# A change to a kernel

A Trainium2 kernel in raw Bass. Each change is traced through the code before it is run; then its result is given, and at the end why.

## The inputs

From the reference program:

~~~python
kernel_name = 'mk_gnn_preln_d2_gnn_r16_b816f7'
~~~

The reference program's inputs, by name, type and shape:

~~~text
x: float32 [6250, 128]
src: int32 [206250]
dst: int32 [206250]
L0_gnn_W_enc: float32 [128, 128]
L0_gnn_b_enc: float32 [128]
L0_gnn_msg_W1: float32 [2, 128, 256]
L0_gnn_msg_b1: float32 [2, 128]
L0_gnn_msg_W2: float32 [2, 128, 128]
L0_gnn_msg_b2: float32 [2, 128]
L0_gnn_upd_W: float32 [2, 128, 256]
L0_gnn_upd_b: float32 [2, 128]
L0_gnn_ln_g: float32 [2, 128]
L0_gnn_ln_b: float32 [2, 128]
L0_gnn_W_out: float32 [128, 128]
L0_gnn_b_out: float32 [128]
L1_gnn_Wl: float32 [3, 128, 128]
L1_gnn_bl: float32 [3, 128]
L1_gnn_Wr: float32 [3, 128, 128]
~~~

## The kernel

This version passes the check below. Parts that the changes do not touch are left out, as marked.

~~~python
from contextlib import ExitStack
import concourse.bass as bass
from concourse import mybir
F32 = mybir.dt.float32
BF16 = mybir.dt.bfloat16
I32 = mybir.dt.int32
F32R = mybir.dt.float32r
ALU = mybir.AluOpType
ACT = mybir.ActivationFunctionType
AX = mybir.AxisListType.X
N = 6250
E = 206250
D = 128
P = 125
NT = N // P
ET = E // P
PAIRS = ET // 2
L0 = 2
L1 = 3
EPS = 1e-5
PARTS = 3
ROW = PARTS * D
W = D + 1
CELL = 128
GROUP = 4
PAIRED = NT // 2
BODY = 2 * NT // GROUP
FIRST = [0, NT // GROUP]
LAST = [(NT - 1) // GROUP, BODY - 1]
RING = 5
KEPT = 10
KEPT_BUFFERS = 5
UNIT = 5
UNIT_RING = 4
UNITS = 2 * NT // UNIT
WIDE = 112
SAMPLE = 33
RG = 4
RK = 10
COLS = RG * RK
WIN = 128 * RK
GW = 32
KS = (NT + 3) // 4
HALVES = [list(range(0, 6)), list(range(6, KS))]
SPARE = KS - 1
SPARE_J = 3
FULL = NT // 4
VISIT = [len(ks) for ks in HALVES]
SLOT = [0, 1, 2, 0, 1, 2, 3]
CELL_RING = 4
LEAD = 8
PAY = 30
KW = 14
TURNED = 2 * KS * RG
FOLD = NT // 4 * 2
MAGIC = 1.5 * 2.0 ** 23
assert ET % SAMPLE == 0 and BODY % RING == 0 and 4 * FULL + 2 == NT and KS == FULL + 1
assert NT * P == N and ET * P == E and NT % 2 == 0 and ET % 2 == 0
ENC, MSG, UPD_H, UPD_M, OUT, LIN_L, LIN_R = 0, 1, 5, 7, 9, 10, 13
NW = 16
B_ENC, B_1, B_UPD, LN_G, LN_B, B_OUT, B_LIN = 0, 1, 3, 5, 7, 9, 10
NB = 13
LOADS = NW + 2 * L0 + NB
STAGES = ["enc", "ab0", "upd0", "ab1", "upd1", "out", "lin0", "lin1", "lin2"]
PB = 5
STAGE0 = {name: PB + NT * k for k, name in enumerate(STAGES)}
SPLITS = ["ab0", "ab1"]
EDGE = ["ab0", "ab1", "lin0", "lin1", "lin2"]
AGG_STAGES = ["upd0", "upd1", "lin0", "lin1", "lin2"]
TB = 10
NB_LOOPS = NT // TB
assert NB_LOOPS * TB == NT and TB % 2 == 0 and TB % PB == 0
class Steps:
    def __init__(self, eng, sem):
        self.eng, self.sem, self.base, self.k, self.i, self.per = eng, sem, 0, 0, None, 0
    def now(self):
        return self.base + self.k if self.i is None else self.i * self.per + (self.base + self.k)
    def did(self, ins):
        ins.then_inc(self.sem, 1)
        self.k += 1
        return self.now()
    def after(self, value):
        self.eng.wait_ge(self.sem, value)
    def last(self):
        self.after(self.now())
    def enter(self, i, per):
        self.base, self.k, self.i, self.per = self.base + self.k, 0, i, per
    def leave(self, times):
        assert self.k == self.per, (self.k, self.per)
        self.base, self.k, self.i = self.base + times * self.per, 0, None
def build(nc, x, src, dst, W_enc, b_enc, msg_W1, msg_b1, msg_W2, msg_b2, upd_W, upd_b, ln_g, ln_b,
          W_out, b_out, Wl, bl, Wr, out):
    with ExitStack() as ctx:
        def sb(name, shape, dt=F32):
            return ctx.enter_context(nc.sbuf_tensor(name, shape, dt))
        def sem(name):
            return ctx.enter_context(nc.semaphore(name))
        table_dram = [nc.dram_tensor(f"table_{n}", [N, ROW], BF16, kind="Internal").ap() for n in "ab"]
        sums_dram = [nc.dram_tensor(f"sums_{u}", [N + P, W], F32, kind="Internal").ap() for u in range(2)]
        rows_dram = nc.dram_tensor("rows_of_h", [N, D], F32, kind="Internal").ap()
        cells_dram = nc.dram_tensor("cells_kept", [PAIRED, 128, 2 * NT * 126], BF16, kind="Internal").ap()
        slots_dram = nc.dram_tensor("slots_turned", [NT + 2, 2, KS, RG * CELL], BF16, kind="Internal").ap()
        regroup_dram = nc.dram_tensor("slots_regrouped", [128, 2, RG, NT * KS], BF16, kind="Internal").ap()
        stack_dram = nc.dram_tensor("rows_stacked", [NT, PARTS, GW, RG, D], BF16, kind="Internal").ap()
        Hf = sb("Hf", [128, (NT + 1) * D])
        Hs = Hf[0:P, :].rearrange("p (t d) -> p t d", d=D)
        H = Hs[:, 1:NT + 1, :]
        AGGf = sb("AGGf", [128, (NT + 1) * W])
        AGGs = AGGf[0:P, :].rearrange("p (t d) -> p t d", d=W)
        AGG = AGGs[:, 1:NT + 1, :]
        selfs = sb("selfs", [128, NT + 1])
        half = NT * ROW // 2
        tab_at = (nc.sbuf_base + 31) // 32 * 32
        tabf = sb("tabf", [128, 2 * half])
        tabr = nc.alloc_sbuf_tensor_at("tabr", [128, NT * 2 * D], F32R, offset=tab_at)
        TABR = tabr[0:P, :].rearrange("p (t c d) -> p t c d", t=NT, c=2)
        TAB = tabf[0:P, :].bitcast(BF16).rearrange("p (n t c d) -> p n t c d", n=2, t=NT, c=PARTS)
        wnat = tabf[:, 0:(NW + L0) * D].rearrange("p (w d) -> p w d", d=D)
        regroup = tabf[:, half:half + RG * (NT + 1) * KS].bitcast(BF16).rearrange("p (a j t k) -> p a j t k", a=2, j=RG, k=KS)
        AGG1 = tabf[0:P, 0:NT * W].rearrange("p (t d) -> p t d", d=W)
        X = tabf[0:P, NT * 2 * D:NT * 3 * D].rearrange("p (t d) -> p t d", d=D)
# ... lines 122 to 128 left out
        before = sb("before", [P, P])
# ... lines 130 to 145 left out
        junk = sb("junk", [P, 1])
        zrow = sb("zrow", [P, W])
        to_slots = sb("to_slots", [128, RG, NT + 1, KS], BF16)
        row32 = sb("row32", [96, 1])
# ... lines 150 to 161 left out
        STAGE_WORDS = PB * 2 * D * 4 + 4 * 128
# ... lines 163 to 165 left out
        KEPT_END = (STAGE_WORDS + KEPT_BUFFERS * kept_words + 7) // 8 * 8
# ... lines 167 to 171 left out
            def carve(shape, dt=F32):
                n = 1
                for k in shape[1:]:
                    n *= k
                size = (n + 1) // 2 if dt == BF16 else n
                a = memory[0:shape[0], at[0]:at[0] + size]
                at[0] += size
                assert at[0] <= words, (at[0], words)
                if dt != F32:
                    a = a.bitcast(dt)[:, 0:n]
                dims = " ".join(f"d{k}" for k in range(1, len(shape)))
                return a.rearrange(f"p ({dims}) -> p {dims}", **{f"d{k}": shape[k] for k in range(1, len(shape))})
# ... lines 184 to 201 left out
        wsel = carve([P, 2, 2])
        rows = carve([P, 2, 2, PARTS, D], BF16)
        part = carve([P, 2, 2, D])
        msum = carve([P, 2, W])
# ... lines 206 to 210 left out
        msgs = carve([128, CELL_RING, RG, W + 1])
        cur = carve([96, 2, RG, D], BF16)
        ovrows = carve([128, PARTS, D], BF16)
        curS = carve([128, 2, VISIT[1], RG], BF16)
        carve = carver(tabf[:, half:2 * half], half)
        slist = [[carve([128, 2, 4 * RG * CELL], BF16) for _ in range(2)] for _ in range(2)]
# ... lines 217 to 276 left out
        psum = ctx.enter_context(nc.psum_tensor("psum", [128, 8, 512], F32))
# ... lines 278 to 302 left out
        s_hi = sem("high_part_ready")
# ... lines 304 to 350 left out
        f_pad = sem("cells_spare_stack_rows_cleared")
# ... lines 352 to 361 left out
        f_stack = sem("cells_stack_stored")
        f_table = sem("cells_source_rows_stored")
        f_list = [[sem(f"cells_slot_list_loaded{w}_{n}") for n in range(2)] for w in range(2)]
        f_cur = [sem(f"cells_stack_loaded{n}") for n in range(2)]
# ... lines 366 to 369 left out
        f_gat = sem("cells_rows_gathered")
# ... lines 371 to 394 left out
        def rows_of_x(dram, sbuf):
            by_row = dram.rearrange("(t p) d -> p t d", p=P)
            return [(by_row[a:b], sbuf[a:b]) for a, b in ((0, WIDE), (WIDE, P))]
        def hold(eng, name, s, value):
            eng.wait_ge(s, value)
            eng.sem_inc(gate[name], 1)
        def load_flag(eng):
            eng.wait_ge(o_flag, 1)
            return eng.value_load(missingi[0:1, 0:1], min_val=0, max_val=1)
        def edge_sp(sp, k, miss):
            with sp.If(miss < 1):
                cells_sp(sp, k) if k < L0 else linear_sp(sp, k - L0)
            with sp.If(miss > 0):
                general_sp(sp, k)
        def edge_pool(pool, k, miss):
            with pool.If(miss < 1):
                cells_pool(pool, k) if k < L0 else linear_pool(pool, k - L0)
            with pool.If(miss > 0):
                general_pool(pool, k)
        def edge_pe(pe, k, miss):
            with pe.If(miss < 1):
                cells_pe(pe, k) if k < L0 else linear_pe(pe, k - L0)
            with pe.If(miss > 0):
                general_pe(pe, k)
        def edge_act(act, k, miss):
            with act.If(miss < 1):
                cells_act(act, k) if k < L0 else linear_act(act, k - L0)
            with act.If(miss > 0):
                general_act(act, k)
        def edge_dve(dve, step, k, miss):
            with dve.If(miss < 1):
                cells_dve(dve, k) if k < L0 else counts_dve(dve, k - L0)
            with dve.If(miss > 0):
                general_dve(dve, step, k)
        def pairs(a):
            return a.rearrange("p c (n e) -> p c n e", e=2)
        def columns(numbers, width, count):
            a = numbers[:, 0:width].rearrange("p (o n e) -> p o n e", o=1, e=2)
            return a.to_broadcast([128, count, width // 2, 2])
        def along(values, width):
            c = values.shape[1]
            return values.rearrange("p c (o e) -> p c o e", o=1).to_broadcast([128, c, width // 2, 2])
        def twice(a):
            return a.rearrange("p (t o) -> p t o", o=1).to_broadcast([128, COLS, 2])
        def sort_sp(sp):
            sp.dma_start(dstl, dst.rearrange("(p t) -> p t", p=P)).then_inc(o_dst, 16)
            sp.wait_ge(o_lo, 1)
            def window(at, u):
                for g in range(RG):
                    start = sp.value_load(loi[0:1, at(g)], min_val=0, max_val=E - WIN)
                    for n, ends in enumerate((src, dst)):
                        sp.dma_start(win[:, u, n, g * RK:(g + 1) * RK], ends[bass.ds(start, WIN)].rearrange("(p t) -> p t", p=128)
                                     ).then_inc(o_win[u], 16)
            for u in range(2):
                window(lambda g: slice(g * (NT + 2) + u, g * (NT + 2) + u + 1), u)
            with sp.Fori(0, NT // 2) as i:
                for u in range(2):
                    sp.wait_ge(o_read, i * 2 + (u + 3))
                    window(lambda g: bass.ds(i * 2 + (g * (NT + 2) + u + 2), 1), u)
            sp.wait_ge(o_over, 1)
            for n, held in enumerate((from_slots, to_slots)):
                for j in range(RG):
                    sp.dma_start(regroup_dram[:, n, j].rearrange("(g r) e -> r g e", g=RG),
                                 held[j * GW:(j + 1) * GW, :, 0:NT].rearrange("r g t k -> r g (t k)")).then_inc(o_move, 16)
            for g in range(RG):
                sp.dma_start(ovidx[g * GW:(g + 1) * GW], ovint[SPARE_J * GW:(SPARE_J + 1) * GW, g, :]).then_inc(o_spread, 16)
# ... lines 461 to 503 left out
            def overflow(n, u):
                pe.wait_ge(o_ov, n + 3)
                pe.wait_ge(o_slot, n + 2)
                at = psOver.rearrange("p (g k) -> p g k", g=RG)
                beyond = over[:, u].rearrange("p (g k) -> p g k", g=RG)
                pe.matmul(at, below_bf[:], otot[:, u].rearrange("p (g o) -> p g o", o=1).to_broadcast([128, RG, RK]), start=True, stop=False)
                for k in range(RK - 1):
                    m = pe.matmul(at[:, :, k + 1:RK], ident_bf[:], beyond[:, :, k:k + 1].to_broadcast([128, RG, RK - 1 - k]),
                                  start=False, stop=k == RK - 2)
                m.then_inc(o_ovr, 1)
            def fill(n, u):
                pe.wait_ge(o_slot, n + 3)
                pe.wait_ge(o_S, n + 2)
                for t in range(COLS):
                    g = t // RK
                    m = pe.matmul(psSlot[:, g * PAY:(g + 1) * PAY], one_slot[:, t, :], payload[:, u, t, :], start=t == 0, stop=t == COLS - 1,
                                  skip_group_check=True)
                m.then_inc(o_perm, 1)
            def turn(n, u):
                pe.wait_ge(o_S, n + 3)
                pe.wait_ge(o_ST, n + 3)
                pe.transpose(psTurn[0:TURNED, 0:CELL // 2].bitcast(BF16), Sb[:, u].rearrange("p a k g -> p (a k g)"), ident_bf[:]
                             ).then_inc(o_turn, 1)
# ... lines 527 to 540 left out
            def totals(n, u):
                act.wait_ge(o_tot, n + 3)
                act.wait_ge(o_rank, n + 2)
                act.copy(rtot[:, u], psTot[:, 0:RG * NT].rearrange("p (g c) -> p g c", g=RG)).then_inc(o_totc, 1)
            def copy_ranks(n, u):
                act.wait_ge(o_rank, n + 3)
                act.wait_ge(o_prod, n + 1)
                act.copy(ranks_bf[:, u], psRank).then_inc(o_rkc, 1)
            def store(n, u, at):
                act.wait_ge(o_turn, n + 4)
                act.wait_ge(o_store[u], at[1])
                act.copy(STb[:, u, :], psTurn[0:TURNED, 0:CELL // 2].bitcast(BF16)).then_inc(o_ST, 1)
                act.wait_ge(o_ST, n + 4)
                act.dma_start(slots_dram[at[0]].rearrange("o a k (g e) -> (o a k g) e", g=RG), STb[:, u, :]).then_inc(o_store[u], 16)
# ... lines 555 to 575 left out
        def sort_dve(dve):
# ... lines 577 to 581 left out
            for g in range(RG):
                step.did(dve.scalar_tensor_tensor(out=less, in0=samp.rearrange("p (o t) -> p o t", o=1).to_broadcast(grid), scalar=float(g * GW),
                                                  in1=tilec[0:P, 0, :].rearrange("p (t o) -> p t o", o=1).to_broadcast(grid),
                                                  op0=ALU.subtract, op1=ALU.is_lt))
                step.last()
# ... lines 587 to 592 left out
            dve.tensor_scalar(loi[:], lo[:], 0.0, float(E - WIN), ALU.max, ALU.min).then_inc(o_lo, 1)
            def find_cells(n, u, loaded, tile):
                dve.wait_ge(o_win[u], loaded)
                a = step.did(dve.tensor_scalar(node[:, u], win[:, u], 1.0, None, ALU.add))
# ... lines 597 to 600 left out
                a = step.did(dve.tensor_scalar(t[0], fr, 1.0 / P, -((P + 1) / 2) / P, ALU.mult, ALU.add))
                b = step.did(dve.tensor_scalar(local[:, u], to, tilec[:, 0, tile], None, ALU.subtract))
                step.did(dve.tensor_tensor(loops[:, u], fr, to, ALU.is_equal))
                step.after(a)
# ... lines 605 to 661 left out
            def find_slots(n, u):
                dve.wait_ge(o_ovr, n + 3)
                a = step.did(dve.scalar_tensor_tensor(out=oslot, in0=psOver, scalar=float(SPARE_J * GW + 1), in1=over[:, u], op0=ALU.add, op1=ALU.mult))
                step.after(a)
                a = step.did(dve.tensor_tensor(slot1[:, u], twice(slot0[:, u]), twice(oslot), ALU.add))
                step.after(a)
                dve.wait_ge(o_perm, n + 2)
                dve.tensor_tensor(pairs(one_slot), columns(col1, CELL, COLS), along(slot1[:, u], CELL), ALU.is_equal).then_inc(o_slot, 1)
            for u in range(2):
                find_cells(u, u, 2 * RG * 16, slice(u, u + 1))
            with dve.Fori(0, NT // 2) as i:
                step.enter(i, 2 * (14 + 15 + 2))
# ... lines 674 to 678 left out
            dve.wait_ge(o_S, NT + 2)
            spare = slice(SPARE_J * GW, (SPARE_J + 1) * GW)
            step.did(dve.tensor_scalar(filled, to_slots[:, :, 0:NT].rearrange("p g t k -> p g (t k)"), 0.0, None, ALU.is_gt))
            step.did(dve.tensor_reduce(selfs[:, 1:NT + 1], extra4[:, :, :, 0], AX, ALU.add))
# ... lines 683 to 694 left out
        def group_done(i, k, pos, extra=0):
            return i * BODY + (BODY + k * (PAIRED * BODY + extra) + pos + 1)
        def before_it(i, k, pos, buffers, extra=0):
            at = pos % BODY
            last = at - buffers if at >= buffers else max(q for q in range(BODY) if q % buffers == at) - BODY
            return group_done(i, k, pos - at + last, extra)
        def cell(pos, c):
            return divmod(pos % BODY * GROUP + c, NT)
        def add_parts(i, k, u):
            return i * 4 + (k * (4 * PAIRED + 2) + (2 if u == 0 else 0) + 1)
        def part_sums(u, p, width):
            return psA[u][0:P, p * D:p * D + width].rearrange("p (o d) -> p o d", o=1)
        def visit_base(kk, extra=0):
            return LEAD + sum(NT * VISIT[q % 2] + extra for q in range(kk))
        def visit_done(i, kk, pos, extra=0):
            return i * VISIT[kk % 2] + (visit_base(kk, extra) + pos + 1)
        def before_visit(i, kk, pos, extra=0):
            n = VISIT[kk % 2]
            at, tile = pos % n, pos // n
            back = n - 3 if at < 3 else 3 if at < 6 else n
            return visit_done(i, kk, tile * n + at - back, extra)
        def part_of(at):
            return 0 if at < 3 else 1
        def part_end(kk, half):
            return 2 if half == 0 else VISIT[kk % 2] - 1
        def part_sums(u, p, width):
            return psA[u][0:P, p * D:p * D + width].rearrange("p (o d) -> p o d", o=1)
        def cells_sp(sp, l):
            for c in range(NB_LOOPS):
                sp.wait_ge(s_tE, STAGE0[EDGE[l]] + (c + 1) * TB)
                if l or c:
                    sp.wait_ge(f_stack, 64 * (NB_LOOPS * l + c))
                for g in range(RG):
                    n = min(GW, P - g * GW)
                    sp.dma_start(stack_dram[c * TB:(c + 1) * TB, :, 0:n, g, :].rearrange("t p i d -> i (t p) d"),
                                 TAB[g * GW:g * GW + n, 1, c * TB:(c + 1) * TB].rearrange("i t p d -> i (t p) d")).then_inc(f_stack, 16)
            for u in range(2):
                sp.wait_ge(o_store[u], 16 + 16 * (NT // 2 + 2 * u))
            sp.wait_ge(f_stack, 64 * NB_LOOPS * (l + 1))
            for h in range(2):
                kk = 2 * l + h
                n = VISIT[h]
                def lists(w, half, at, free):
                    sp.wait_ge(f_toN, free)
                    k0 = HALVES[h][3 * half]
                    k1 = HALVES[h][part_end(kk, half)] + 1
                    for a, rows in ((0, 128), (1, 96)):
                        sp.dma_start(slist[w][half][0:rows, a, 0:(k1 - k0) * RG * CELL], slots_dram[at, a, k0:k1, :]
                                     .rearrange("o k e -> o (k e)").to_broadcast([rows, (k1 - k0) * RG * CELL])).then_inc(f_list[w][half], 16)
                def stack(half, at, free):
                    sp.wait_ge(f_gat, free)
                    sp.dma_start(cur[:, half].rearrange("q g d -> q (g d)"), stack_dram[at].rearrange("o p i g d -> (o p i) (g d)")
                                 ).then_inc(f_cur[half], 16)
                for half in range(2):
                    lists(0, half, slice(1, 2), visit_base(kk, 3))
                sp.wait_ge(f_gat, visit_base(kk, 2))
                with sp.Fori(0, NT // 2) as i:
                    for w in range(2):
                        for half in range(2):
                            end = part_end(kk, half)
                            stack(half, bass.ds(i * 2 + w, 1), i * (2 * n) + visit_done(w - 1, kk, end, 2))
                            lists(1 - w, half, bass.ds(i * 2 + (w + 2), 1), i * (2 * n) + visit_done(w - 1, kk, end, 3))
                    if h == 0:
                        both = bass.ds(i * 2, 2)
                        sp.dma_start(table_dram[0].rearrange("(t p) d -> p t d", p=P)[:, both, :],
                                     TAB[:, 0, both].rearrange("p t c d -> p t (c d)")).then_inc(f_table, 16)
                stack(0, slice(NT - 1, NT), visit_done(NT - 1, kk, 2, 2))
                sp.wait_ge(f_list[0][1], 32 * (kk + 1) * (NT // 2 + 1))
        def cells_pool(pool, l):
            hold(pool, "pool", s_tE, STAGE0[EDGE[l]] + NT)
            pool.memset(msgs[:, :, :, D:W], 1.0).then_inc(f_one, 1)
            hold(pool, "pool", f_one, l + 1)
            if l == 0:
                hold(pool, "pool", o_spread, 16 * RG)
            for h in range(2):
                kk = 2 * l + h
                n, ks = VISIT[h], HALVES[h]
                def own_slots(tile, u, free):
                    hold(pool, "pool", f_toE, free)
                    pool.tensor_copy(curS[:, u, 0:n, :], to_slots[:, :, tile, ks[0]:ks[-1] + 1].rearrange("p g o k -> p (o k) g")).then_inc(f_own, 1)
                def far_rows(i, w):
                    t = i * 2 + w
                    hold(pool, "pool", f_gat, i * (2 * n) + visit_done(w - 1, kk, n - 1, 2))
                    pool.tensor_copy(ovcur[:, 0:1], ovidx[:, bass.ds(t, 1)]).then_inc(f_ovi, 1)
                    hold(pool, "pool", f_ovi, t + (l * NT + 1))
                    pool.indirect_dma_start(ovrows.rearrange("p c d -> p (c d)"), None, table_dram[0],
                                            bass.IndirectOffsetOnAxis(ap=ovcur[:, 0:1], axis=0)).then_inc(f_over, 16)
                if h:
                    hold(pool, "pool", f_table, 16 * PAIRED * (l + 1))
                own_slots(slice(0, 1), 0, visit_base(kk, 1))
                with pool.Fori(0, NT // 2) as i:
                    for w in range(2):
                        if h:
                            far_rows(i, w)
                        own_slots(bass.ds(i * 2 + (w + 1), 1), 1 - w, i * (2 * n) + visit_done(w - 1, kk, n - 1, 1))
        def cells_pe(pe, l):
            for h in range(2):
                kk = 2 * l + h
                n, ks = VISIT[h], HALVES[h]
                def gather(i, pos):
                    at, tile = pos % n, pos // n
                    if at in (0, 3):
                        half = part_of(at)
                        pe.wait_ge(f_cur[half], i * 16 + (kk * (NT + 1 - half) + tile + 1) * 16)
                    pe.wait_ge(f_toN, visit_done(i, kk, pos, 3))
                    pe.wait_ge(f_msg, before_visit(i, kk, pos))
                    if ks[at] == SPARE:
                        pe.wait_ge(f_over, i * 16 + (l * NT + tile + 1) * 16)
                    b, k = SLOT[at], ks[at]
                    for g in range(RG):
                        for p in range(PARTS):
                            for j in range(RG):
                                q = j * GW
                                s = 4 * k + j
                                if s < NT:
                                    fr, rows = toN[:, b, g * CELL + q:g * CELL + q + GW], TAB[:, 0, s, p, :]
                                elif j == SPARE_J:
                                    fr, rows = ident_bf[:, g * GW:(g + 1) * GW], ovrows[:, p, :]
                                else:
# ... lines 814 to 816 left out
                        for j in range(RG):
                            q = j * GW
                            m = pe.matmul(psCell[b][q:q + GW, g * D:(g + 1) * D], toB[:, b, g * CELL + q:g * CELL + q + GW], cur[:, part_of(at), g, :],
                                          start=g == 0 and 4 * k + j >= NT and j != SPARE_J, stop=True,
                                          tile_position=(0, q), skip_group_check=True)
                    m.then_inc(f_gat, 1)
                def scatter(i, pos):
                    pe.wait_ge(f_toE, visit_done(i, kk, pos, 1))
                    pe.wait_ge(f_msg, visit_done(i, kk, pos))
                    half = part_of(pos)
                    first = pos in (0, 3)
                    if first:
                        pe.wait_ge(f_add[half], i + (kk * (NT + half) + 1 + half))
                    for g in range(RG):
                        q = g * GW
                        m = pe.matmul(psA[half][q:q + GW, 0:W], toE[:, SLOT[pos], g, :], msgs[:, SLOT[pos], g, 0:W], start=first,
                                      stop=pos == part_end(kk, half), tile_position=(0, q), skip_group_check=True)
                    m.then_inc(f_sca, 1)
                pe.wait_ge(f_msg, visit_base(kk))
                for pos in range(2):
                    gather(0, pos)
                with pe.Fori(0, NT) as i:
                    for pos in range(n):
                        gather(i, pos + 2)
                        scatter(i, pos)
        def cells_act(act, l):
            for h in range(2):
                kk = 2 * l + h
                act.wait_ge(f_sca, visit_base(kk))
                with act.Fori(0, NT) as i:
                    for pos in range(VISIT[h]):
                        act.wait_ge(f_gat, visit_done(i, kk, pos, 2))
                        act.wait_ge(f_sca, before_visit(i, kk, pos))
                        act.activation(msgs[:, SLOT[pos], :, 0:D], psCell[SLOT[pos]].rearrange("p (c d) -> p c d", d=D), ACT.Relu
                                       ).then_inc(f_msg, 1)
        def cells_dve(dve, l):
            for h in range(2):
                kk = 2 * l + h
                n = VISIT[h]
                def by_node(i, w, pos):
                    at, tile = pos % n, w + pos // n
                    v, half = tile % 2, part_of(at)
                    if at in (0, 3):
                        dve.wait_ge(f_list[v][half], i * 32 + 32 * (kk * (NT // 2 + 1 - v) + tile // 2 + 1))
                    dve.wait_ge(f_gat, i * (2 * n) + before_visit(w, kk, pos, 2))
                    c = (at - 3 * half) * RG * CELL
                    span = slice(c, c + RG * CELL)
                    dve.tensor_scalar(toN[:, SLOT[at]], slist[v][half][0:P, 0, span], row1[0:P, :], None, ALU.is_equal)
                    dve.tensor_scalar(toB[:, SLOT[at]], slist[v][half][0:96, 1, span], row32[:], None, ALU.is_equal).then_inc(f_toN, 1)
                def by_slot(i, w, pos):
                    at, tile = pos % n, w + pos // n
                    if at == 0:
                        dve.wait_ge(f_own, i * 2 + (kk * (NT + 1) + tile + 1))
                    dve.wait_ge(f_sca, i * (2 * n) + before_visit(w, kk, pos))
                    dve.tensor_tensor(toE[:, SLOT[at]], col1[:, 0:GW].rearrange("p (o e) -> p o e", o=1).to_broadcast([128, RG, GW]),
                                      curS[:, tile % 2, at, :].rearrange("p (g o) -> p g o", o=1).to_broadcast([128, RG, GW]),
                                      ALU.is_equal).then_inc(f_toE, 1)
                def sums(half, at, done, before):
                    hold(dve, "dve", f_sca, done)
                    hold(dve, "dve", f_add[1 - half], before)
                    dve.tensor_tensor(AGGs[:, at, :], AGGs[:, at, :], part_sums(half, 0, W), ALU.add).then_inc(f_add[half], 1)
                dve.wait_ge(f_gat, visit_base(kk, 2))
                for pos in range(3):
                    by_node(0, 0, pos)
                dve.wait_ge(f_sca, visit_base(kk))
                by_slot(0, 0, 0)
                with dve.Fori(0, NT // 2) as i:
                    for w in range(2):
                        for pos in range(n):
                            by_node(i, w, pos + 3)
                            by_slot(i, w, pos + 1)
                            if pos == 2:
                                sums(1, bass.ds(i * 2 + w, 1), i * (2 * n) + visit_done(w - 1, kk, n - 1), i * 2 + (kk * NT + w + 1))
                            if pos == 5:
                                sums(0, bass.ds(i * 2 + (w + 1), 1), i * (2 * n) + visit_done(w, kk, 2), i * 2 + (kk * (NT + 1) + w + 2))
                sums(1, slice(NT, NT + 1), visit_done(NT - 1, kk, n - 1), (kk + 1) * NT + 1)
            dve.wait_ge(f_add[1], 1 + 2 * (l + 1) * (NT + 1))
            dve.wait_ge(f_add[0], 1 + 2 * (l + 1) * NT)
            dve.sem_inc(s_agg, 1)
        def kept_chunk(i, l, c):
            return i * (UNITS // 2) + ((l - 1) * PAIRED * (UNITS // 2) + c)
        def linear_sp(sp, l):
            if l == 0:
                with sp.Fori(0, PAIRED) as i:
                    for pos in range(BODY):
                        sp.wait_ge(l_Cc, group_done(i, 0, pos))
                        sp.dma_start(cells_dram[bass.ds(i, 1), :, pos * GROUP * 126:(pos + 1) * GROUP * 126].rearrange("o p e -> (o p) e"),
                                     cells[:, pos % RING].rearrange("p c e -> p (c e)")).then_inc(l_keep[pos % RING], 16)
                for kept_slot in l_keep:
                    sp.wait_ge(kept_slot, 16 + 16 * (PAIRED * BODY // RING))
                return
            with sp.Fori(0, PAIRED) as i:
# ... lines 909 to 913 left out
        def widen(eng, copy, i, l, q):
            c, e = divmod(q, 2)
            rounds = UNITS // 2 // KEPT_BUFFERS
            eng.wait_ge(l_load[c % KEPT_BUFFERS], i * (16 * rounds) + (16 * ((l - 1) * PAIRED * rounds + c // KEPT_BUFFERS + 1)))
            eng.wait_ge(l_unit, i * UNITS + ((l - 1) * PAIRED * UNITS + q + 1))
            held = kept[c % KEPT_BUFFERS][0:P, e * UNIT * 126:(e + 1) * UNIT * 126]
            copy(cells_r[:, q % UNIT_RING], held.rearrange("p (c e) -> p c e", c=UNIT)).then_inc(l_cast[e], 1)
        def linear_pool(pool, l):
            def own_slots(tile, u):
                at = u * NT
                for a in range(2):
                    pool.tensor_copy(curS2[:, at:at + 4 * FULL, a, :].rearrange("p (k j) e -> p k j e", j=RG),
                                     regroup[:, a, :, tile, 0:FULL].rearrange("p j o k -> p k j o").to_broadcast([128, FULL, RG, 2]))
                    o = pool.tensor_copy(curS2[:, at + 4 * FULL:at + NT, a, :], regroup[:, a, 0:2, tile, FULL].to_broadcast([128, 2, 2]))
                o.then_inc(l_own, 1)
            def far_rows(i, u):
                hold(pool, "pool", l_ovd[u], i + (l * PAIRED + 1))
                pool.tensor_copy(ovcur[:, u:u + 1], ovidx[:, bass.ds(i * 2 + u, 1)]).then_inc(l_ovi, 1)
                hold(pool, "pool", l_ovi, i * 2 + (l * NT + u + 1))
                pool.indirect_dma_start(ovrow[:, u, :], None, rows_dram, bass.IndirectOffsetOnAxis(ap=ovcur[:, u:u + 1], axis=0)
                                        ).then_inc(l_ovr[u], 16)
            if l == 0:
# ... lines 936 to 941 left out
                hold(pool, "pool", s_tab, (l + 1) * NB_LOOPS)
                own_slots(slice(0, 1), 0)
            hold(pool, "pool", h_rows, 32 * NB_LOOPS * (l + 1))
            with pool.Fori(0, PAIRED) as i:
# ... lines 946 to 956 left out
            def count(i, pos):
                b = pos % BODY % RING
                pe.wait_ge(l_from, group_done(i, l, pos, 2))
                pe.wait_ge(l_Cc, before_it(i, l, pos, RING))
                for c in range(GROUP):
                    m = pe.matmul(psMsg[b][0:P, c * P:(c + 1) * P], oneE[:, b, c, 0, 0:P], oneE[:, b, c, 1, 0:P],
                                  start=True, stop=True, skip_group_check=True)
                m.then_inc(l_C, 1)
            def far_total(i, u):
                pe.wait_ge(l_ovr[u], i * 16 + 16 * (l * PAIRED + 1))
                pe.wait_ge(l_ovo[u], i + (l * PAIRED + 1))
                pe.matmul(psA[u][0:P, 0:D], ovone[:, u, 0:P], ovrow[:, u, :], start=False, stop=False, skip_group_check=True).then_inc(l_ovd[u], 1)
# ... lines 969 to 981 left out
            def total_kept(i, q):
                c, e = divmod(q, 2)
                pe.wait_ge(l_cast[e], i * (UNITS // 2) + ((l - 1) * PAIRED * (UNITS // 2) + c + KEPT_BUFFERS + 1))
                u, first = divmod(q * UNIT, NT)
                if first == 0:
                    pe.wait_ge(l_agg, i * 2 + (l * (NT + 1) + u + 2))
                if first + UNIT == NT:
                    far_total(i, u)
                for k in range(UNIT):
                    m = pe.matmul(psA[u][0:P, 0:2 * D], cells_r[:, q % UNIT_RING, k, 0:P], TABR[:, first + k].rearrange("p c d -> p (c d)"),
                                  start=first + k == 0, stop=first + k == NT - 1, skip_group_check=True)
                m.then_inc(l_unit, 1)
# ... lines 994 to 1020 left out
            def onehots(i, pos):
                for u in range(2):
                    if pos == FIRST[u]:
                        dve.wait_ge(l_own, i * 2 + (l * (NT + 1) + u + 1))
                dve.wait_ge(l_C, before_it(i, l, pos, RING, 2))
                for a, numbers in enumerate((col1, colg)):
                    o = dve.tensor_tensor(pairs(oneE[:, pos % RING, :, a, :]), columns(numbers, 126, GROUP),
                                          along(curS2[:, pos * GROUP:(pos + 1) * GROUP, a, :], 126), ALU.is_equal)
                o.then_inc(l_from, 1)
            def far_onehots(i, u):
                hold(dve, "dve", l_ovd[u], i + (l * PAIRED + 1))
                dve.tensor_scalar(ovone[:, u, :], colg[:], ovto[:, bass.ds(i * 2 + u, 1)], None, ALU.is_equal).then_inc(l_ovo[u], 1)
            def sums(i, at, u, pos):
                hold(dve, "dve", l_sum, group_done(i, l, pos))
                add = add_parts(i, l, u)
                dve.scalar_tensor_tensor(out=AGGs[:, at, 0:D], in0=Hs[:, at, :], scalar=selfs[0:P, at], in1=part_sums(u, 2, D),
                                         op0=ALU.mult, op1=ALU.add).then_inc(l_add, 1)
                hold(dve, "dve", l_add, add)
                dve.tensor_tensor(AGGs[:, at, 0:D], AGGs[:, at, 0:D], part_sums(u, 1, D), ALU.add).then_inc(l_add, 1)
                hold(dve, "dve", l_add, add + 1)
                dve.tensor_tensor(AGGs[:, at, 0:D], AGGs[:, at, 0:D], part_sums(u, 0, D), ALU.add).then_inc(l_agg, 1)
            def sums_kept(i, at, u, q):
                hold(dve, "dve", l_unit, i * UNITS + ((l - 1) * PAIRED * UNITS + q + 1 + UNIT_RING))
                dve.scalar_tensor_tensor(out=AGGs[:, at, 0:D], in0=Hs[:, at, :], scalar=selfs[0:P, at], in1=part_sums(u, 1, D),
                                         op0=ALU.mult, op1=ALU.add).then_inc(l_add, 1)
                hold(dve, "dve", l_add, i * 2 + (4 * PAIRED + 2 + (l - 1) * (NT + 1) + (1 if u == 0 else 0) + 1))
                dve.tensor_tensor(AGGs[:, at, 0:D], AGGs[:, at, 0:D], part_sums(u, 0, D), ALU.add).then_inc(l_agg, 1)
# ... lines 1048 to 1099 left out
        def staged(name):
            return STAGE0[name] + 2 * STAGES.index(name)
        def stage_pool(pool, name, ready, value, source=H):
            base = staged(name)
            hold(pool, "pool", s_tT, base)
            hold(pool, "pool", ready, value)
            with pool.Fori(0, NB_LOOPS) as i:
                for t in range(TB):
                    hold(pool, "pool", s_tT, i * TB + (base + t + 1 - PB))
                    pool.tensor_copy(tile_in[:, t % PB, 0, :], source[:, bass.ds(i * TB + t, 1), :]).then_inc(s_in, 1)
            hold(pool, "pool", s_in, base + NT)
            pool.sem_inc(s_in, 2)
        def general_pool(pool, k):
# ... lines 1113 to 1119 left out
            for u in range(2):
                pool.dma_start(sums_dram[u][N:N + P, :], zrow[:]).then_inc(g_add[k][u], 16)
            tables = 2 if k < L0 else 1
            done = 2 * PAIRS * k + 2
# ... lines 1124 to 1147 left out
            def turn(i, t):
                u = t % 2
                pe.wait_ge(s_in, i * TB + (base_in + t + 1))
                m = pe.transpose(psT[u][:, 0:P], tile_in[:, t % PB, 0, :], ident[0:P, 0:P])
                if name in AGG_STAGES:
                    pe.wait_ge(s_agg_in, i * TB + (AGG_STAGES.index(name) * (NT + 1) + t + 1))
                    m = pe.transpose(psT[u][:, 128:128 + P], tile_in[:, t % PB, 1, :], ident[0:P, 0:P])
                m.then_inc(s_tT, 1)
            def multiply(i, t):
                u = t % 2
                pe.wait_ge(s_tC, i * TB + (base + t + 1))
                pe.wait_ge(used, i * TB + (base_used + t + 1 - PB))
                for n, (which, rhs, at, stop) in enumerate(products):
                    start = n == 0 or products[n - 1][3]
                    m = pe.matmul(psO[t % PB][0:P, at:at + rhs.shape[1]], hT[:, u, which, 0:P], rhs, start=start, stop=stop)
                m.then_inc(s_tO, 1)
# ... lines 1164 to 1170 left out
        def general_pe(pe, k):
            done = 2 * PAIRS * k + 2
            with pe.Fori(0, PAIRS) as i:
                for u in range(2):
                    pe.wait_ge(g_drep, i * 2 + (u - 1 + done))
                    pe.wait_ge(g_same, i * 2 + done)
                    pe.transpose(psD[u][0:P, 0:P], drep[:, u, :], ident[0:P, 0:P]).then_inc(g_dT, 1)
                for u in range(2):
                    pe.wait_ge(g_same, i * 2 + (u + 1 + done))
                    pe.wait_ge(g_msg, i * 2 + (u + 1 + done))
                    pe.wait_ge(g_cp, i * 2 + done)
                    pe.matmul(psM[u][0:P, 0:W], same[:, u, :], msg[:, u, :], start=True, stop=True).then_inc(g_sum, 1)
        def norm_act(act, n):
            act.wait_ge(s_var, n + 1)
            act.activation(std[:], var[:], ACT.Sqrt, bias=eps[:]).then_inc(s_std, 1)
# ... lines 1186 to 1195 left out
                def copy(t):
                    act.wait_ge(s_tT, i * TB + (base_in + t + 1))
                    act.wait_ge(s_tO, i * TB + (base + t - 1))
                    act.copy(hT[:, t % 2, 0:n, 0:P], psT[t % 2][:, 0:n * 128].rearrange("k (n p) -> k n p", n=n)[:, :, 0:P]
                             ).then_inc(s_tC, 1)
                def high(t):
                    hold(act, "act", s_raw, i * TB + (PB + t + 1 + split * NT))
                    act.copy(TAB[:, :, bass.ds(i * TB + t, 1), 0, :], raw[:, t % PB].rearrange("p n (o d) -> p n o d", o=1)).then_inc(s_hi, 1)
                def middle(t):
                    hold(act, "act", s_rest, i * TB + (t + 1 + split * NT))
                    act.copy(TAB[:, :, bass.ds(i * TB + t, 1), 1, :], rest[:, t % PB].rearrange("p n (o d) -> p n o d", o=1)).then_inc(s_mid, 1)
                def stage(t):
                    act.copy(tile_in[:, t % PB, 1, :], AGG[:, bass.ds(i * TB + t, 1), 0:D]).then_inc(s_agg_in, 1)
# ... lines 1209 to 1229 left out
        def general_act(act, k):
            done = 2 * PAIRS * k + 2
            with act.Fori(0, PAIRS) as i:
                for u in range(2):
                    act.wait_ge(g_sum, i * 2 + (u + 1 + done))
                    act.wait_ge(g_add[k][u], i * 16 + 16)
                    act.copy(msum[:, u, :], psM[u][0:P, 0:W]).then_inc(g_cp, 1)
        def norm_dve(dve, step, n, source, to, l=None):
# ... lines 1238 to 1255 left out
            if l is not None:
                step.last()
                step.did(dve.tensor_tensor(to, to, bias[:, LN_G + l:LN_G + l + 1, :].to_broadcast(per_tile), ALU.mult))
                step.last()
                dve.tensor_tensor(to, to, bias[:, LN_B + l:LN_B + l + 1, :].to_broadcast(per_tile), ALU.add).then_inc(s_h, 1)
        def split_dve(dve, l):
            base, done = STAGE0[f"ab{l}"], l * NT
# ... lines 1263 to 1285 left out
        def update_dve(dve, step, l):
            base = STAGE0[f"upd{l}"]
            with dve.Fori(0, NB_LOOPS) as i:
                step.enter(i, 4 * TB)
                now = {}
                for t in range(TB + 3):
# ... lines 1292 to 1301 left out
                    if 2 <= t <= TB + 1:
                        r = t - 2
                        tile = H[:, bass.ds(i * TB + r, 1), :]
                        hold(dve, "dve", s_dve, now[r, 1])
                        now[r, 2] = step.did(dve.tensor_tensor(tile, tmp[:, r % PB, 1:2, :], tile, ALU.add))
                    if t >= 3:
                        r = t - 3
# ... lines 1309 to 1311 left out
        def linear_dve(dve, step, l):
            base, last = STAGE0[f"lin{l}"], l == L1 - 1
            with dve.Fori(0, NB_LOOPS) as i:
                step.enter(i, (3 if last else 2) * TB)
                now = {}
                for t in range(TB + 3):
# ... lines 1318 to 1330 left out
                    if 2 <= t <= TB + 1 and last:
                        r = t - 2
                        hold(dve, "dve", s_dve, now[r, 1])
                        tile = X[:, bass.ds(i * TB + r, 1), :]
                        step.did(dve.tensor_tensor(tile, tile, raw[:, r % PB, 0:1, :], ALU.add))
                step.leave(NB_LOOPS)
            step.last()
            if last:
                dve.sem_inc(s_fin, 1)
        def store_rows(act, c):
            at = slice(c * TB, (c + 1) * TB)
            for a, b in ((0, WIDE), (WIDE, P)):
                act.dma_start(rows_dram.rearrange("(t p) d -> p t d", p=P)[a:b, at, :], H[a:b, at, :]).then_inc(h_rows, 16)
        def table_act(act, l):
# ... lines 1345 to 1351 left out
            for c in range(NB_LOOPS + 1):
# ... lines 1353 to 1356 left out
                if c >= 1:
                    at = slice((c - 1) * TB, c * TB)
                    act.wait_ge(s_rest, 2 * NT + l * NB_LOOPS + c)
                    act.copy(TAB[:, 0, at, 1, :], AGG[:, at, 0:D]).then_inc(s_mid, 1)
        def table_dve(dve, step, l):
            step.last()
            done = 2 * NT + l * NB_LOOPS
            if l:
                for c in range(NB_LOOPS + 1):
                    if c < NB_LOOPS:
                        at = slice(c * TB, (c + 1) * TB)
                        dve.tensor_scalar(H[:, at, :], H[:, at, :], 0.0, None, ALU.max).then_inc(s_relu, 1)
                    if c >= 1:
                        at = slice((c - 1) * TB, c * TB)
                        dve.wait_ge(s_relu, l * NB_LOOPS + c)
                        dve.wait_ge(s_hi, done + c)
                        dve.tensor_tensor(TABR[:, at, 1, :], H[:, at, :], TABR[:, at, 0, :].bitcast(F32), ALU.subtract).then_inc(s_tab, 1)
                return
            for c in range(NB_LOOPS + 2):
                if c < NB_LOOPS:
                    at = slice(c * TB, (c + 1) * TB)
                    dve.tensor_scalar(H[:, at, :], H[:, at, :], 0.0, None, ALU.max).then_inc(s_relu, 1)
                if 1 <= c <= NB_LOOPS:
                    at = slice((c - 1) * TB, c * TB)
                    dve.wait_ge(s_relu, l * NB_LOOPS + c)
                    dve.wait_ge(s_hi, done + c)
                    dve.tensor_tensor(AGG[:, at, 0:D], H[:, at, :], TAB[:, 0, at, 0, :], ALU.subtract).then_inc(s_rest, 1)
                if c >= 2:
                    at = slice((c - 2) * TB, (c - 1) * TB)
                    dve.wait_ge(s_rest, done + c - 1)
                    dve.wait_ge(s_mid, done + c - 1)
# ... lines 1388 to 1439 left out
        def _(sp):
# ... lines 1441 to 1446 left out
                          (wnat[:, UPD_H + l, :], upd_W[l, :, 0:D]),
                          (wnat[:, UPD_M + l, :], upd_W[l, :, D:2 * D]),
                          (wnat[:, NW + l, :], msg_W2[l]),
                          (b2col[:, l:l + 1], msg_b2[l].rearrange("(d o) -> d o", o=1))]
            for l in range(L1):
                loads += [(wnat[:, LIN_L + l, :], Wl[l]), (wnat[:, LIN_R + l, :], Wr[l])]
            rows_of = [b_enc] + [v[l] for v in (msg_b1, upd_b, ln_g, ln_b) for l in range(L0)] \
                + [b_out] + [bl[l] for l in range(L1)]
            for k, b in enumerate(rows_of):
                loads.append((bias[:, k, :], b.rearrange("(o d) -> o d", o=1).to_broadcast([P, D])))
            assert len(loads) == LOADS
            for to, fr in loads:
                sp.dma_start(to, fr).then_inc(s_w, 16)
            sp.wait_ge(s_const, 1)
            for p in range(PARTS):
                sp.dma_start(stack_dram[:, p, P % GW:GW, RG - 1, :], zrow[0:NT, 0:D // 2].bitcast(BF16).rearrange("t (o d) -> t o d", o=1)
                             .to_broadcast([NT, GW - P % GW, D])).then_inc(f_pad, 16)
            sort_sp(sp)
            sp.wait_ge(f_pad, 16 * PARTS)
            miss = load_flag(sp)
            for k in range(L0):
                edge_sp(sp, k, miss)
            sp.wait_ge(s_agg, L0)
            for fr, to in rows_of_x(x, X):
                sp.dma_start(to, fr).then_inc(s_x, 16)
            sp.wait_ge(o_move, 32 * RG)
            sp.dma_start(regroup[:, :, :, 0:NT, :].rearrange("p a j t k -> p (a j) (t k)"), regroup_dram.rearrange("p a j e -> p (a j) e")
                         ).then_inc(l_list, 16)
            for k in range(L0, L0 + L1):
                edge_sp(sp, k, miss)
            sp.wait_ge(s_fin, 1)
            for to, fr in rows_of_x(out, X):
                sp.dma_start(to, fr).then_inc(s_out, 16)
            sp.wait_ge(s_out, 32)
        @block.gpsimd
        def _(pool):
            pool.memset(ones[:], 1.0).then_inc(s_pset, 1)
            pool.memset(ident[:], 0.0).then_inc(s_pset, 1)
            pool.memset(zrow[:], 0.0).then_inc(s_pset, 1)
            pool.memset(eps[:], EPS).then_inc(s_pset, 1)
            pool.memset(abias[:], 0.0).then_inc(s_pset, 1)
# ... lines 1488 to 1516 left out
            for empty in (l_from, l_C, l_Cc, l_sum):
                pool.sem_inc(empty, BODY)
            for empty in (f_toN, f_toE, f_gat, f_msg, f_sca):
                pool.sem_inc(empty, LEAD)
            for empty in f_add + l_ovd:
# ... lines 1522 to 1598 left out
        def _(dve):
# ... lines 1600 to 1607 left out
            dve.wait_ge(s_const, 1)
            for b in range(PARTS):
                step.did(dve.tensor_scalar(row32[b * GW:(b + 1) * GW], row1[b * GW:(b + 1) * GW], float(b * GW), None, ALU.subtract))
            for g in range(RG):
                rows = slice(g * GW, (g + 1) * GW)
                step.did(dve.tensor_scalar(colg[rows, :], col1[rows, 0:126], float(g * GW), None, ALU.subtract))
            step.last()
# ... lines 1615 to 1666 left out
_INS = ["x", "src", "dst", "L0_gnn_W_enc", "L0_gnn_b_enc", "L0_gnn_msg_W1", "L0_gnn_msg_b1", "L0_gnn_msg_W2",
        "L0_gnn_msg_b2", "L0_gnn_upd_W", "L0_gnn_upd_b", "L0_gnn_ln_g", "L0_gnn_ln_b", "L0_gnn_W_out",
        "L0_gnn_b_out", "L1_gnn_Wl", "L1_gnn_bl", "L1_gnn_Wr"]
def kernel(**inputs):
# ... lines 1671 to 1675 left out
    for name in _INS:
        a = np.ascontiguousarray(inputs[name])
        arrays[f"in_{name}"] = a
        args.append(nc.dram_tensor(f"in_{name}", a.shape, mybir.dt.from_np(a.dtype), kind="ExternalInput").ap())
    args.append(nc.dram_tensor("out_0", (N, D), F32, kind="ExternalOutput").ap())
# ... lines 1681 to 1683 left out
~~~

## The check

Each version is built for the chip and then run in the instruction-level simulator with its race detector on. The run must end, and the outputs must be finite and agree with the reference within bounds. A version can fail by a data race, a semaphore race, a deadlock, NaN or inf, wrong values, a read of memory that it has not written, or a refusal by the build. The simulator fills memory that was never written with NaN and refuses most reads of bytes that still belong to an earlier tile.

## Change 1, to the kernel above

~~~diff
--- before.py
+++ after.py
@@ -101,7 +101,7 @@
         cells_dram = nc.dram_tensor("cells_kept", [PAIRED, 128, 2 * NT * 126], BF16, kind="Internal").ap()
         slots_dram = nc.dram_tensor("slots_turned", [NT + 2, 2, KS, RG * CELL], BF16, kind="Internal").ap()
         regroup_dram = nc.dram_tensor("slots_regrouped", [128, 2, RG, NT * KS], BF16, kind="Internal").ap()
-        stack_dram = nc.dram_tensor("rows_stacked", [NT, PARTS, GW, RG, D], BF16, kind="Internal").ap()
+        stack_dram = nc.dram_tensor("rows_stacked", [NT + 1, PARTS, GW, RG, D], BF16, kind="Internal").ap()
         Hf = sb("Hf", [128, (NT + 1) * D])
         Hs = Hf[0:P, :].rearrange("p (t d) -> p t d", d=D)
         H = Hs[:, 1:NT + 1, :]
@@ -741,24 +741,17 @@
                     for a, rows in ((0, 128), (1, 96)):
                         sp.dma_start(slist[w][half][0:rows, a, 0:(k1 - k0) * RG * CELL], slots_dram[at, a, k0:k1, :]
                                      .rearrange("o k e -> o (k e)").to_broadcast([rows, (k1 - k0) * RG * CELL])).then_inc(f_list[w][half], 16)
-                def stack(half, at, free):
-                    sp.wait_ge(f_gat, free)
-                    sp.dma_start(cur[:, half].rearrange("q g d -> q (g d)"), stack_dram[at].rearrange("o p i g d -> (o p i) (g d)")
-                                 ).then_inc(f_cur[half], 16)
                 for half in range(2):
                     lists(0, half, slice(1, 2), visit_base(kk, 3))
-                sp.wait_ge(f_gat, visit_base(kk, 2))
                 with sp.Fori(0, NT // 2) as i:
                     for w in range(2):
                         for half in range(2):
                             end = part_end(kk, half)
-                            stack(half, bass.ds(i * 2 + w, 1), i * (2 * n) + visit_done(w - 1, kk, end, 2))
                             lists(1 - w, half, bass.ds(i * 2 + (w + 2), 1), i * (2 * n) + visit_done(w - 1, kk, end, 3))
                     if h == 0:
                         both = bass.ds(i * 2, 2)
                         sp.dma_start(table_dram[0].rearrange("(t p) d -> p t d", p=P)[:, both, :],
                                      TAB[:, 0, both].rearrange("p t c d -> p t (c d)")).then_inc(f_table, 16)
-                stack(0, slice(NT - 1, NT), visit_done(NT - 1, kk, 2, 2))
                 sp.wait_ge(f_list[0][1], 32 * (kk + 1) * (NT // 2 + 1))
         def cells_pool(pool, l):
             hold(pool, "pool", s_tE, STAGE0[EDGE[l]] + NT)
@@ -795,7 +788,7 @@
                     at, tile = pos % n, pos // n
                     if at in (0, 3):
                         half = part_of(at)
-                        pe.wait_ge(f_cur[half], i * 16 + (kk * (NT + 1 - half) + tile + 1) * 16)
+                        pe.wait_ge(f_cur[half], i * 16 + (kk * (NT + 1) + tile + 1) * 16)
                     pe.wait_ge(f_toN, visit_done(i, kk, pos, 3))
                     pe.wait_ge(f_msg, before_visit(i, kk, pos))
                     if ks[at] == SPARE:
@@ -842,13 +835,26 @@
         def cells_act(act, l):
             for h in range(2):
                 kk = 2 * l + h
+                def stack(half, at):
+                    act.dma_start(cur[:, half].rearrange("q g d -> q (g d)"), stack_dram[at].rearrange("o p i g d -> (o p i) (g d)")
+                                  ).then_inc(f_cur[half], 16)
                 act.wait_ge(f_sca, visit_base(kk))
+                act.wait_ge(f_gat, visit_base(kk, 2))
+                act.wait_ge(f_stack, 64 * NB_LOOPS * (l + 1))
+                for half in range(2):
+                    if kk:
+                        act.wait_ge(f_cur[half], 16 * kk * (NT + 1))
+                    stack(half, slice(0, 1))
                 with act.Fori(0, NT) as i:
                     for pos in range(VISIT[h]):
                         act.wait_ge(f_gat, visit_done(i, kk, pos, 2))
                         act.wait_ge(f_sca, before_visit(i, kk, pos))
                         act.activation(msgs[:, SLOT[pos], :, 0:D], psCell[SLOT[pos]].rearrange("p (c d) -> p c d", d=D), ACT.Relu
                                        ).then_inc(f_msg, 1)
+                        if pos in (2, VISIT[h] - 1):
+                            stack(part_of(pos), bass.ds(i + 1, 1))
+                for half in range(2):
+                    act.wait_ge(f_cur[half], 16 * (kk + 1) * (NT + 1))
         def cells_dve(dve, l):
             for h in range(2):
                 kk = 2 * l + h
@@ -1459,10 +1465,12 @@
                 sp.dma_start(to, fr).then_inc(s_w, 16)
             sp.wait_ge(s_const, 1)
             for p in range(PARTS):
-                sp.dma_start(stack_dram[:, p, P % GW:GW, RG - 1, :], zrow[0:NT, 0:D // 2].bitcast(BF16).rearrange("t (o d) -> t o d", o=1)
+                sp.dma_start(stack_dram[0:NT, p, P % GW:GW, RG - 1, :], zrow[0:NT, 0:D // 2].bitcast(BF16).rearrange("t (o d) -> t o d", o=1)
                              .to_broadcast([NT, GW - P % GW, D])).then_inc(f_pad, 16)
+            sp.dma_start(stack_dram[NT].rearrange("p i g d -> (p i) g d"), zrow[0:96, 0:D // 2].bitcast(BF16).rearrange("t (o d) -> t o d", o=1)
+                         .to_broadcast([96, RG, D])).then_inc(f_pad, 16)
             sort_sp(sp)
-            sp.wait_ge(f_pad, 16 * PARTS)
+            sp.wait_ge(f_pad, 16 * PARTS + 16)
             miss = load_flag(sp)
             for k in range(L0):
                 edge_sp(sp, k, miss)
~~~

### Trace

1. The diff in order.
 - `stack_dram` grows from NT to NT + 1 = 51 rows.
 - `cells_sp` loses `stack`, the wait `f_gat >= visit_base(kk, 2)`, and the closing load of row NT-1.
 - The `f_cur` target in `gather` changes from a factor NT + 1 - half to NT + 1.
 - `cells_act` now issues the loads into `cur[:, half]`: one per half before the loop, one per half in each trip, and a wait per half at the end.
 - The pad stores are limited to rows 0:NT, a fourth store zeroes row NT, and the `f_pad` target becomes 64.

2. Shapes and bounds. `stack_dram[NT]` as (p i) g d has 3*32 = 96 rows of [4, 128]. The source is `zrow[0:96, 0:64]` bitcast to 128 BF16 and broadcast over RG. `zrow` has 125 rows and 129 words, so it covers this. `bass.ds(i + 1, 1)` runs 1..50, and row 50 exists. `cur[:, half]` is 96 partitions of 512 elements, equal to 3*32 rows of 4*128. The Trainium skill's DMA page gives ACT as an HWDGE issuer for plain copies, and there is no cast here.

3. Is row 50 written before it is read? SP issues four `f_pad` DMAs, waits for 64, and only then enters `edge_sp`, where the `f_stack` stores are issued. ACT waits `f_stack >= 64 * NB_LOOPS * (l + 1)`, 320 for l=0. All four pads and all 20 stores therefore precede ACT's first read. Rows 125..127 of the last group are still padded for tiles 0..49. No unwritten DRAM byte is read.

4. `f_cur` counts. Each kk has one initial load plus NT in-loop loads per half, 51 in all, for both halves. kk=0, tile 0: the PE waits for 16, met by the initial load. Tile 25: target 26*16, and the load for tile 25 is the 26th. Tile 50 on half 0 (the PE's look-ahead `gather(49, n)`): target 51*16, met by the load issued in trip 49 at pos 2. kk=1, tile 0: (51+1)*16 = 832, the first load after 816. The old factor NT + 1 - half fitted 50 loads on half 1; the new one fits 51.

5. Can a load overwrite `cur` while the PE reads it? At pos 2 ACT has passed `f_gat >= visit_done(i, kk, 2, 2)`, which for kk=0, i=0 is 8+3 = 11: gathers 0, 1 and 2 are complete and none later reads `cur[:, 0]` until tile i+1. At pos n-1 the value is 14 for n=6, so gathers 3..5 are complete, and half 1 is free. In h=1, n=7, pos 6 plays this role and gathers 3..6 are covered. The base is right: each phase makes NT*n + 2 gathers, which is the `extra=2` form. The semaphore is attached to the last matmul of the gather, and the skill's TensorE page says matmuls complete in program order. The wait sits in front of the DMA on ACT's sequencer; that the Relu may still be running is irrelevant, since it reads PSUM and writes `msgs`, not `cur`.

6. Phase boundaries. For kk=1 ACT waits `f_gat >= visit_base(1, 2)` = 8 + 300 + 2 = 310, which includes the two look-ahead gathers that read `cur[:, 0]` for tile 50. It also waits for 16*51 on each half, so the unread tile-50 load on half 1 has landed before the next write of it. The write-after-write closes.

7. Could two in-flight DMAs share `f_cur[half]`? The skill's DMA page warns of this. In trip i the next load of a half follows a gather that waited for the previous full count, so at most one is outstanding per half. The unconsumed half 1 load is waited on by ACT itself. Each target is met only by its own increments.

8. Deadlock. ACT's start for kk=1 needs the PE's last scatters and its two look-ahead gathers. Those need `f_cur[0]` = 816, issued in trip 49 at pos 2 before any closing wait, and `f_msg` from `before_visit(49, kk, n)`, which is a past visit. The PE then waits `f_msg >= visit_base(1)`, already given by ACT's finished loop, and `f_cur`, which ACT issues without needing any new gather. In the loop, half 0 of tile i+1 is requested by the PE at pos n-2 and needs only the Relu of pos 2. Half 1 of tile i+1, needed at PE pos 1, needs the Relu of (i, n-1), whose gather was issued at PE pos n-3. No cycle.

9. Removed SP waits. `slist` is read only by DVE, which `f_toN` tracks, and `lists` still waits on it; its first call waits `visit_base(kk, 3)`, all earlier reads. `f_list[0][1]` is still waited on at the end. The table store reads `TAB`, which has been complete since the `s_tE` wait, and pool waits the full `f_table` count. Nothing relied on `f_gat` there.

10. Rewriting `stack_dram` for l=1. SP writes rows 0:NT after `s_tE` of ab1, downstream of the sums, scatters and gathers that waited on every load of rows 0..49. The one load not consumed by a gather reads row 50, which is never rewritten. Closed.

11. Is the memory of `cur` shared with other phases? The carver placement is left out. Before l=0, the f_stack wait carries `s_tE` of ab0 + NT, so stage users are finished. SP's `o_store` waits come after its stack stores, so ACT does not inherit them. Whether `STb` overlaps `cur` is in unseen lines, though ACT's own sort and two stages lie between.

12. After a layer, the row-50 load on half 1 may still be flying when DVE raises `s_agg`. ACT waits for it before going on, and hT copies by ACT feed the PE products that DVE evacuates, so those stage writes follow the wait. Only pool's copies into `tile_in` could run ahead; whether they touch `cur[:, 1]` is left out. `cur` is carved after `msgs` (2080 words alone), while `tile_in` is 1280 words. The printed lines show no overlap.

13. Values. Tile 50 on half 0 formerly used row 49 again, and its product is a look-ahead that no scatter uses. Now it is zeros, finite. All tiles 0..49 get the same rows as before.

14. Weighing. The counts, bounds and read-after-write chains all close. The riskiest new access is the last half 1 load, unread by any gather, closed by `act.wait_ge(f_cur[half], 16 * (kk + 1) * (NT + 1))`. A hidden overlap with `tile_in` or `STb` is the remaining doubt, which would show as a data race. The forecast is a pass.

Verdict before the run: it passes the check (chance of passing: 82 in 100).

### Result

The version failed with a data race.

~~~text
RaceCondition: Single-core race (core 0)
WRITE(tabf) without proper synchronization with prior op WRITE(tabf) that updates cells_slot_list_loaded0_1 to 1648, but this WRITE only waited on cells_slot_list_loaded0_1 >= 1632. The prior op is SDMA packets on HWDGE queue of SP (qSPDynamicHW) engines 0,1,2,3,4,5,6,7,8,9,10,11,12,13,14,15 (#919 on engine 0).
Prior Instruction I-577 :  SP DMACopy out=[dt.bfloat16@tabf_set+23296:[[38400, 128], [1, 2048]], R64[SP_bcreg0_lo:SP_bcreg0_hi]] in=[dt.bfloat16@slots_turned_set:R[SP_tmp_575][[0, 128], [1, 2048]], R64[SP_bcreg0_lo:SP_bcreg0_hi]] queue=qSPDynamicHW mode=Copy oob_is_err=True cce_op=AluOpType.bypass single_packet=False ant_dge_precooked=True  update:S[cells_slot_list_loaded0_1]+=16
Current Instruction I-9940 : ACT TensorCopy out=[dt.bfloat16@tabf_set:R[Activation_tmp_9947][[38400, 125], [19200, 2], [1, 128]]] in=[dt.float32@arena_set+2048:[[11790, 125], [1, 256]]]  update:S[high_part_ready]++1
~~~

## Trying a fix

The prior write is SP's `lists` load into `slist[0][1]`. A phase makes 26 such loads of two DMAs, so two phases reach 1664; 1648 is the last load's first DMA. It is the look-ahead for tile 50, which DVE never reads on half 1: its last wait, tile 48, is 32 * (26 + 25) = 1632. ACT's later `TAB` copy inherits only that. SP waits for 1664 but signals nobody; step 9 missed this. The removed `stack(0, slice(NT - 1, NT), ...)` was issued behind those lists on SP's queue, and its `f_cur[0]` increments, awaited by PE, likely carried their completion. Moving it to ACT set off the race. A repair can give `tabf`'s later writers 1664. DVE before `s_agg` suits both layers; the other three list semaphores are fully consumed.

~~~diff
--- before.py
+++ after.py
@@ -897,4 +897,5 @@
                                 sums(0, bass.ds(i * 2 + (w + 1), 1), i * (2 * n) + visit_done(w, kk, 2), i * 2 + (kk * (NT + 1) + w + 2))
                 sums(1, slice(NT, NT + 1), visit_done(NT - 1, kk, n - 1), (kk + 1) * NT + 1)
+            dve.wait_ge(f_list[0][1], 64 * (l + 1) * (NT // 2 + 1))
             dve.wait_ge(f_add[1], 1 + 2 * (l + 1) * (NT + 1))
             dve.wait_ge(f_add[0], 1 + 2 * (l + 1) * NT)
~~~

DVE now counts 1664 after layer 0 and 3328 after layer 1, so the `TAB` copies that depend on its later work inherit both DMAs. SP issues the last load without needing `s_agg`, so no cycle forms, and SP's own wait keeps the next layer's increments behind the count. The remaining doubt is another order that the moved loads carried, such as reuse of `cur` by left-out code. A pass is likely. Chance of passing: 85 in 100.

The patched version passed the check.

The run confirms that DVE's full-count wait removes the race, and no second fault showed; the patched version was not run on a chip. It cures the fault and keeps the loads of `cur` on ACT. It holds `s_agg` until an unread list has landed, earlier than the first reuse in ab1 needs. The same wait at the end of `cells_act`, beside its `f_cur` waits, is another place (not run).

## Why change 1 failed

A wait for the full count orders a DMA's writes before what follows on the waiting engine, and before other engines only where that engine passes it on. SP's closing wait passes nothing to ACT before the first `TAB` copies of ab1; DVE's wait passes it through its later increments. The lines that raise `s_raw`, for which `high` waits, are left out; the pass bears that path out.

Before the change, the closing `stack(0, slice(NT - 1, NT), ...)` stood behind the list on SP's queue, and the PE's look-ahead `gather` waited for it. This likely carried the order. The Trainium skill's DMA page makes that sound only if the later DMA uses every engine the earlier one did. By that page only the full count means landed, so a chip lacks the order too: a late list would corrupt the table. With a whole update stage between, a hit is improbable (not run).

The trace in hindsight. Step 9 fell short. Its sentences "`f_list[0][1]` is still waited on at the end" and "Nothing relied on `f_gat` there" hold as they stand, but it assumed that SP's wait protects every later writer of those bytes, and that only DVE's reads of `slist` matter. It looked for the dependants of the removed waits, not for what the removed final DMA's completion had carried.

The printed code shows the gap. `slist` is carved from `tabf[:, half:2 * half]`, which is the second table of `TAB`. The look-ahead `by_node(i, w, pos + 3)` reaches only at = 0..2 of tile 50. The last `f_cur[0]` target of kk=1, 16 * 2 * 51 = 1632 (the counterpart of the 816 that steps 4 and 8 give for kk=0), was formerly reached by an SP DMA issued after those lists.

Step 12 asked the right question about an unread prefetch, but only for `cur`. Step 14 then weighed wrongly: it named the last half 1 load of `cur` as the riskiest access and an overlap with `tile_in` or `STb` as the remaining doubt, and left out the list prefetch. The patched version passed with that prefetch alone closed.

To carry over. When a DMA moves to another engine's queue, check which earlier DMAs of the old queue its completion had covered, above all unread look-ahead loads into aliased memory. A wait on the issuing engine helps another engine only if something passes it on.
